# A change to a kernel

A Trainium2 kernel in raw Bass. Each change is traced through the code before it is run; then its result is given, and at the end why.

## The inputs

The reference program's inputs, by name, type and shape:

~~~text
L0_attn_x: float32 [16, 512, 256]
L0_attn_w_q: float32 [16, 256]
L0_attn_b_q: float32 [16]
L0_attn_w_k: float32 [16, 256]
L0_attn_b_k: float32 [16]
L0_ffn_weight: float32 [256, 256]
L1_attn_qkv_w: float32 [256, 768]
L1_attn_c1: float32 []
L1_attn_c2: float32 []
L1_attn_conv1_w: float32 [4, 1, 3]
L1_attn_gn_g: float32 [4]
L1_attn_gn_b: float32 [4]
L1_attn_conv2_w: float32 [1, 4, 3]
L1_attn_conv2_b: float32 [1]
L1_attn_ch_w1: float32 [256, 64]
L1_attn_ch_b1: float32 [64]
L1_attn_ch_w2: float32 [64, 256]
L1_attn_ch_b2: float32 [256]
L1_attn_proj_w: float32 [256, 256]
L1_attn_proj_b: float32 [256]
L1_ffn_shared_w1: float32 [512, 256]
L1_ffn_shared_w2: float32 [256, 512]
L1_ffn_expert_w1: float32 [8, 512, 256]
L1_ffn_expert_w2: float32 [8, 256, 512]
L1_ffn_router_w: float32 [8, 256]
L1_ffn_ln_gamma: float32 [256]
L1_ffn_ln_beta: float32 [256]
~~~

## The kernel

This version passes the check below. Parts that the changes do not touch are left out, as marked.

~~~python
import numpy as np
import concourse.bass as bass
from concourse import mybir
from contextlib import ExitStack
F32 = mybir.dt.float32
F32R = mybir.dt.float32r
F16 = mybir.dt.float16
BF16 = mybir.dt.bfloat16
I32 = mybir.dt.int32
ALU = mybir.AluOpType
ACT = mybir.ActivationFunctionType
AX = mybir.AxisListType
P = 128
B, SEQ, D = 16, 512, 256
TOK = B * SEQ
# ... lines 16 to 27 left out
SLOT = 256
NGT = SLOT // P
NF = TOK // SLOT - NE + 1
NHALF = (TOK + NE * (P - 1)) // P - NF * NGT
NPAIR = -(-NHALF // NGT)
# ... lines 33 to 37 left out
NLATE = NF - NEARLY
assert NEARLY <= -(-(BEARLY * SEQ - NE * (SLOT - 1)) // SLOT)
NG = NF + NPAIR
CAP = TOK + SLOT
ROWS = NE * CAP + SLOT
HREC, RREC = D + 1, D + 1
# ... lines 44 to 46 left out
NGR, NGB, NGS, NGY, NGI = 5, 4, 3, 4, 8
# ... lines 48 to 53 left out
PER = {
# ... lines 55 to 59 left out
    "qks": NT, "chw": 4, "Ml": 1, "x3": NT, "HTl": 2, "Sl": FC, "y": NT, "r": 2, "rg": 1, "rout": 8, "acc": 2, "rank": 1, "place": 3, "hid": 1,
        "gTr": 1, "gT": 1, "gTl": 1, "gnb": 1, "gup": FC, "gsilu": FC, "gSh": 1, "gSl": 1, "gdown": NGT, "gy": 1, "gx": 1,
    "gn": NGT,
}
def at(name, b, i=0):
    return PER[name] * b + i + 1
# ... lines 66 to 68 left out
def program(nc, t, ctx):
# ... lines 70 to 92 left out
    before = sb("before", [P, P], BF16)
# ... lines 94 to 97 left out
    mhalf = sb("mhalf", [P, 2 * NT])
# ... lines 99 to 101 left out
    wqk = sb("wqk", [P, DC, P])
    bqk = sb("bqk", [P, 1])
# ... lines 104 to 118 left out
    W0T = sb("W0T", [P, DC, D], F32R)
# ... lines 120 to 130 left out
    e2s = sb("e2s", [P, NE + 1, D])
# ... lines 132 to 153 left out
    bst = ring("bst", 4, [P, NT, 6])
    mv = ring("mv", 4, [P, NT, 2])
    rstd = ring("rstd", 4, [P, NT])
# ... lines 157 to 165 left out
    QS = ring("QS", 2, [P, GC, 6])
# ... lines 167 to 176 left out
    q_exi = sb("q_exi", [P, NF], I32)
    q_offi = sb("q_offi", [P, NF], I32)
    group_w = sb("group_w", [P, NF])
    group_first = sb("group_first", [P, NF])
# ... lines 181 to 214 left out
    S = ring("S", 2, [P, SEQ])
    Sh = sb("Sh", [P, FC, SEQ], F16)
    Sl = sb("Sl", [P, FC, SEQ], F16)
    R = ring("R", 2, [P, NT, RREC])
# ... lines 219 to 264 left out
    G_h = ring("G_h", NGR, [P, NGT, HREC])
    G_r = ring("G_r", NGR, [P, NGT, RREC])
    G_T = ring("G_T", NGB, [P, 2, DC, SLOT], F16)
    G_y = ring("G_y", NGY, [P, NGT, D])
# ... lines 269 to 309 left out
    m_z = sb("m_z", [P, NRUN])
    m_end = sb("m_end", [P, NRUN])
    m_rs = sb("m_rs", [P, NRUN + 1])
    m_d = sb("m_d", [P, NRUN])
    m_dd = sb("m_dd", [P, NRUN])
    m_ex = sb("m_ex", [P, NPAIR * NGT])
    m_e8 = sb("m_e8", [P, NPAIR * NGT])
    m_e16 = sb("m_e16", [P, NPAIR * NGT])
# ... lines 318 to 326 stand in the diff
    xv = t["x"].rearrange("(b j p) d -> b p j d", j=NT, p=P)
    xTv = t["xT"].rearrange("(c p) (b n) -> b p c n", p=P, n=SEQ)
    small = [
        (pw[:], t["pw"].rearrange("(c p) n -> p c n", p=P)),
        (wvT[:], t["wvT"].rearrange("(c p) n -> p c n", p=P)),
        (cw1[:], t["cw1"].rearrange("(c p) n -> p c n", p=P)),
        (cw2[:], t["cw2"]), (cb1[:], t["cb1"]), (cb2[:], t["cb2"]),
        (pb_row[:], t["pb"].to_broadcast([P, D])), (gam[:], t["gam"].to_broadcast([P, D])), (bet[:], t["bet"].to_broadcast([P, D])),
# ... lines 335 to 341 left out
    first = [(wqk[:], t["wqk"].rearrange("(c p) m -> p c m", p=P), "wqk"), (bqk[:], t["bqk"], "bqk"),
             (w0[:], t["w0"].rearrange("(c p) i -> p c i", p=P), "w0l"),
# ... lines 344 to 350 left out
    def half(w, j):
        return (w - NF) * NGT + j
    def tr_bank(w):
        return banks[0 if w < NSINGLE or w % 2 == 0 else 6]
    def up_bank(w, i):
        return banks[((1, 3), (4, 5))[w % 2][i]]
    def down_bank(w):
        return banks[2 if w < NSINGLE or w % 2 == 0 else 7]
    def before_in_bank(w):
# ... lines 360 to 365 stand in the diff
    h_flat = o_h[:].rearrange("p b c j -> p (b c j)")
    sq_flat = o_sq[:].rearrange("p b c j -> p (b c j)")
    A_flat = o_A[:].rearrange("p b c j -> p (b c j)")
    A_one = o_A[:, :, 0, :]
    NO = 27
    NROW = 4
    def sp_program():
        def load_x(b):
# ... lines 374 to 384 left out
        def load_e1(q):
# ... lines 386 to 388 left out
            if q == 1:
                sp.wait_ge(s["et0"], 1)
            elif q >= 2:
                sp.wait_ge(s["et1"], q)
                sp.wait_ge(s["dgm"], q)
            w = t["sw1"] if e == NE else t["ew1"][e]
            sp.dma_start(e1n[:], w.rearrange("(c p) n -> p c n", p=P)).then_inc(s["e0n"], 16)
        def load_e2(q):
# ... lines 397 to 399 left out
            if q >= 1:
                sp.wait_ge(s["et0"], q + 1)
# ... lines 402 to 416 left out
        def pad_rows():
            sp.wait_ge(s["vset"], 1)
# ... lines 419 to 422 left out
        def maxima(b):
            if not NROW <= b < B:
                return
            with nc.allow_non_contiguous_dma(reason="a column of each tile into one row"):
                for j in range(NT):
                    sp.wait_ge(s["max"], at("max", b, j))
                    sp.dma_start(Qs[96:97, j * P:(j + 1) * P].bitcast(F32), NM[b % 2][:, j:j + 1].bitcast(F32)).then_inc(s["nmd"], 16)
        sp.dma_start(wqk[:], first[0][1]).then_inc(s["wqk"], 16)
# ... lines 431 to 470 left out
        def gload(w):
            if not 0 <= w < NG:
# ... lines 473 to 484 left out
            if w == NF:
                sp.wait_ge(s["hpads"], 16 * NE)
                sp.wait_ge(s["mixed"], NMIX)
            if w >= NGR:
                sp.wait_ge(s["gTr"], at("gTr", w - NGR))
                sp.wait_ge(s["gid"], w - NGR + 1)
            if w < NF:
                o = sp.value_load(q_offi[0:1, w:w + 1], min_val=0, max_val=NE * CAP)
                row_of[w] = o
                sp.dma_start(G_h[w % NGR][:], hrec[bass.DynSlice(o, SLOT), :].rearrange("(p j) c -> p j c", p=P)).then_inc(s[f"gath{w % NGR}"], 16)
            else:
                for j in range(NGT):
                    o = sp.value_load(m_offi[0:1, half(w, j):half(w, j) + 1], min_val=0, max_val=NE * CAP)
                    row_of[w, j] = o
                    sp.dma_start(G_h[w % NGR][:, j, :], hrec[bass.DynSlice(o, P), :]).then_inc(s[f"gath{w % NGR}"], 16)
        def rload(w):
            if not 0 <= w < NG:
# ... lines 502 to 508 left out
            if w == NF:
                sp.wait_ge(s["rpads"], 16 * NE)
            if w >= NGR:
                sp.wait_ge(s["gx"], at("gx", w - NGR))
                sp.wait_ge(s["veg"], w - NGR + 1)
            if w < NF:
                sp.dma_start(G_r[w % NGR][:], rrec[bass.DynSlice(row_of[w], SLOT), :].rearrange("(p j) c -> p j c", p=P)).then_inc(s[f"gatr{w % NGR}"], 16)
            else:
                for j in range(NGT):
                    sp.dma_start(G_r[w % NGR][:, j, :], rrec[bass.DynSlice(row_of[w, j], P), :]).then_inc(s[f"gatr{w % NGR}"], 16)
# ... lines 519 to 527 left out
        for w in range(NEARLY):
            gload(w)
            if w < NGR:
                rload(w)
            elif w > NGR:
                rload(w - 1)
        rload(NEARLY - 1)
        for w in range(NEARLY, NG + 4):
# ... lines 536 to 541 left out
        for w in range(NG - NGY, NG):
            sp.wait_ge(s[f"out{w % NGY}"], 16 * NGT * (w // NGY + 1))
    def pe_program():
        def proj(b):
# ... lines 546 to 550 left out
            for c in range(DC):
                last = pe.matmul(banks[0][:], wqk[:, c, :], XT[:, c, :], start=c == 0, stop=c == DC - 1)
# ... lines 553 to 572 left out
        def scoreT(b, k):
# ... lines 574 to 577 left out
            else:
                pe.wait_ge(s["nmd"], 16 * NT * (b - NROW + 1))
# ... lines 580 to 608 left out
        def ffn(b, i):
            if not 0 <= b < B:
                return
            if b == 0 and i == 0:
                pe.wait_ge(s["W0T"], 1)
# ... lines 614 to 617 left out
            for j in (2 * i, 2 * i + 1):
                out = banks[3][:, j % 2 * D:(j % 2 + 1) * D]
                for c in range(DC):
                    pe.matmul(out, T1h[:, c, j * P:(j + 1) * P], W0T[:, c, :], start=c == 0, stop=False)
                    last = pe.matmul(out, T1l[:, c, j * P:(j + 1) * P], W0T[:, c, :], start=False, stop=c == DC - 1)
# ... lines 623 to 697 left out
        def nb(g):
# ... lines 699 to 701 left out
            if g >= 1:
                pe.wait_ge(s["e2s"], g + 2)
            if g == B // GB - 1:
                pe.wait_ge(s["guard"], 20)
# ... lines 706 to 738 left out
        def hT(b, k):
# ... lines 740 to 742 left out
            if b == 0:
                pe.wait_ge(s["guard"], 10)
# ... lines 745 to 814 left out
        def w0sum():
            pe.wait_ge(s["rest"], 1)
            pe.matmul(banks[2][:, 0:1], ones[:], wsum[:, 0:1], start=True, stop=True).then_inc(s["w0sum"], 1)
        def w0T():
# ... lines 819 to 822 left out
            last.then_inc(s["w0T"], 1)
# ... lines 824 to 834 left out
        def rest_gate():
            pe.wait_ge(s["tiny"], NTINY)
            pe.wait_ge(s["rest"], 9)
            pe.wait_ge(s["W0T"], 1)
            for c in range(DC):
                last = pe.matmul(banks[2][:, 0:NE], betc[:, c:c + 1].to_broadcast([P, P]), rw[:, c, :], start=c == 0, stop=c == DC - 1)
            last.then_inc(s["csum"], 1)
        def map_et0(q):
            if not 0 <= q < NMAP:
                return
            pe.wait_ge(s["m0"], 7 * q + 5)
            if q == 1:
                pe.wait_ge(s["e2s"], 1)
# ... lines 848 to 854 left out
            last.then_inc(s["et0"], 1)
        def map_et1(q):
            if not 0 <= q < NMAP:
                return
            pe.wait_ge(s["m1"], 5 * q + 5)
            if q == 1:
                pe.wait_ge(s["ET1"], 1)
            elif q >= 2:
                pe.wait_ge(s["ET0"], q + 1)
# ... lines 864 to 868 left out
            last.then_inc(s["et1"], 1)
        def map_dg(q):
            if not 0 <= q < NMAP:
                return
            pe.wait_ge(s["m1"], 5 * q + 5)
            if q < 2:
                pe.wait_ge(s["ET0"], q + 1)
            else:
                pe.wait_ge(s["ET1"], q + 1)
            for c in range(DC):
                last = pe.matmul(banks[6 if q < 2 else 2][:, c * P:(c + 1) * P], esc[:, 1, c:c + 1].to_broadcast([P, P]), ident[:], start=True, stop=True)
            last.then_inc(s["dgm"], 1)
# ... lines 881 to 889 left out
        def guard_max(w):
            pe.wait_ge(s["guard"], 10 * w + 1)
            if w == 0:
                pe.wait_ge(s["ET1"], 2)
            else:
                pe.wait_ge(s["e2s"], NMAP)
            pe.transpose(banks[2 if w else 7][0:1, 0:P], smax[:, NE + 1:NE + 2], ident[:]).then_inc(s["smaxT"], 1)
        def guard_bound(w):
            pe.wait_ge(s["guard"], 10 * w + 3)
            if w == 0:
                pe.wait_ge(s["e2s"], 2)
            pe.matmul(banks[2 if w else 6][:, 0:1], ones[0:1, :], tmp2[0:1, 4:5], start=True, stop=True).then_inc(s["sbound"], 1)
        def guard_bias(w):
            pe.wait_ge(s["guard"], 10 * w + 4)
            pe.wait_ge(s["ET0"], NMAP if w else 1)
# ... lines 905 to 912 left out
            last.then_inc(s["bias"], 1)
        pe.wait_ge(s["const"], NCONST)
        pe.wait_ge(s["vset"], 4)
        expert_of = {}
        def gTr(w):
            if not 0 <= w < NG:
                return
            pe.wait_ge(s[f"gath{w % NGR}"], gathered(w))
# ... lines 921 to 924 left out
            for c in range(DC):
                for j in range(NGT):
                    o = c * SLOT + j * P
                    last = pe.transpose(tr_bank(w)[:, o:o + P], G_h[w % NGR][:, j, c * P:(c + 1) * P], ident[:])
            last.then_inc(s["gTr"], 1)
        def gup(w, i):
            if not 0 <= w < NG:
                return
            f0 = 2 * i
            if f0 == 0:
                if w == 0:
                    pe.wait_ge(s["early"], NFIRST)
                    pe.wait_ge(s["guard"], 20)
                if w == NEARLY:
                    pe.wait_ge(s["sort"], NSORT)
                if w == NF:
                    pe.wait_ge(s["mixed"], NMIX)
                if w < NF:
                    expert_of[w, 0] = expert_of[w, 1] = bass.DynSlice(pe.value_load(q_exi[0:1, w:w + 1], min_val=0, max_val=NE - 1), 1)
                else:
                    for h in range(NGT):
                        expert_of[w, h] = bass.DynSlice(pe.value_load(m_exi[0:1, half(w, h):half(w, h) + 1], min_val=0, max_val=NE - 1), 1)
# ... lines 947 to 955 left out
            bk, gt = up_bank(w, i), G_T[w % NGB]
            for ff in (f0, f0 + 1):
                o = (ff - f0) * SLOT
                for a, b, e in [(0, SLOT, expert_of[w, 0])] if w < NF else [(j * P, (j + 1) * P, expert_of[w, j]) for j in range(NGT)]:
# ... lines 960 to 963 left out
        def gdown(w, j):
            if not 0 <= w < NG:
                return
            if j == 0:
                pe.wait_ge(s["gSl"], at("gSl", w))
            if j == 0:
                if before_in_bank(w) >= 0:
                    pe.wait_ge(s["gy"], at("gy", before_in_bank(w)))
                elif w > 0:
                    pe.wait_ge(s["y"], at("y", B - 1, 3))
# ... lines 974 to 980 stand in the diff
        w_row()
        w0sum()
        w_all()
        score(0, 0)
        score(0, 1)
        score(0, 2)
        w0T()
# ... lines 988 to 1399 left out
        gdown(11, 0)
        gdown(11, 1)
# ... lines 1402 to 1404 left out
        gdown(12, 0)
        gdown(12, 1)
# ... lines 1407 to 1410 left out
        gdown(13, 0)
        gdown(13, 1)
        for w in range(WLOOP, NG + 7):
# ... lines 1414 to 1416 left out
            gdown(w - 4, 0)
            gdown(w - 4, 1)
    def act_program():
        def qk(b):
# ... lines 1421 to 1425 left out
            act.activation(Qs[0:64, :], banks[0][0:64, :], ACT.Identity, bias=bqk[0:64, :])
            act.activation(Ks[0:64, :], banks[0][64:128, :], ACT.Identity, bias=bqk[64:128, :])
            act.activation(Qs[64:128, :], banks[0][0:64, :], ACT.Identity, bias=bqk[0:64, :]).then_inc(s["qkhi"], 1)
# ... lines 1429 to 1440 left out
        def x1c(b, j):
            if not 0 <= b < B:
                return
            act.wait_ge(s["mv0"], NT * b + j + 1)
            act.activation(X1[:, j, :], X1[:, j, :], ACT.Identity, bias=mv[0][:, j, 0:1], scale=-1.0).then_inc(s["x1c"], 1)
        def sq2(b, j):
# ... lines 1447 to 1451 left out
            if b >= 2 and j == 0:
                act.wait_ge(s["ve1"], b - 1)
            act.activation(junk2[:, j % 2, :], X2[b % NX2][:, j, :], ACT.Square, scale=D ** -0.5 / T_UP,
                           accum_out=SQ2[b % 2][:, j:j + 1]).then_inc(s["sq2"], 1)
        def x2s(b, j):
            if not 0 <= b < B:
                return
            if j == 0:
                act.wait_ge(s["rs1"], b + 1)
# ... lines 1461 to 1463 left out
        def sq3(b, j):
# ... lines 1465 to 1469 left out
            if b >= 2 and j == 0:
                act.wait_ge(s["ve2"], b - 1)
# ... lines 1472 to 1489 left out
        def gate_r(b):
# ... lines 1491 to 1495 left out
            act.activation(R1[:], banks[4][0:RED, 0:1], ACT.Relu, bias=cb1[:], scale=1.0 / (SEQ * T_UP)).then_inc(s["gate_r"], 1)
# ... lines 1497 to 1535 left out
        def hn(b, j):
            if not 0 <= b < B:
                return
            if j == 0:
                act.wait_ge(s["rs2"], b + 1)
# ... lines 1541 to 1543 left out
                if b < 2:
                    act.wait_ge(s["guard"], 10)
            act.activation(HN[b % 2][:, j, 0:D], X2[b % NX2][:, j, :], ACT.Copy, scale=R3[b % 4][:, 0, j:j + 1]).then_inc(s["hn"], 1)
        def HT_(b, k):
# ... lines 1548 to 1550 left out
            if b == B - 1:
                act.wait_ge(s["guard"], 20)
# ... lines 1553 to 1561 left out
        def silu(b, f):
# ... lines 1563 to 1567 left out
            act.activation(S[f % 2][:], banks[(7, 6)[f % 2]][:], ACT.Silu, bias=e1b[:, NE, f:f + 1],
# ... lines 1569 to 1576 left out
        def map_r0(q):
            if not 0 <= q < NMAP:
                return
            act.wait_ge(s["m0"], 7 * q + 3)
            for c in range(FC):
                last = act.activation(e1n[:, c, :], e1n[:, c, :], ACT.Identity, bias=rne[:, 0:1], scale=esr[:, 0, c:c + 1])
            last.then_inc(s["eround0"], 1)
        def map_r1(q):
            if not 0 <= q < NMAP:
                return
            act.wait_ge(s["m1"], 5 * q + 3)
            w = e2n if q else e2n0
            for c in range(DC):
                last = act.activation(w[:, c, :], w[:, c, :], ACT.Identity, bias=rne[:, 0:1], scale=esr[:, 1, c:c + 1])
            last.then_inc(s["eround1"], 1)
        def map_E0(q):
            if not 0 <= q < NMAP:
                return
            act.wait_ge(s["et0"], q + 1)
            b16 = banks[6 if q < 2 else 2][:].bitcast(F16)
            act.activation(E1T[:, expert(q), :, :], b16.rearrange("p (c m) -> p c m", m=FF), ACT.Copy).then_inc(s["ET0"], 1)
        def map_E1(q):
            if not 0 <= q < NMAP:
                return
            act.wait_ge(s["et1"], q + 1)
            b16 = banks[7 if q < 2 else 2][:].bitcast(F16)
            act.activation(E2T[:, expert(q), :, :], b16.rearrange("p (c m) -> p c m", m=D), ACT.Copy).then_inc(s["ET1"], 1)
        def map_s(q):
            if not 0 <= q < NMAP:
                return
            act.wait_ge(s["dgm"], q + 1)
            act.activation(e2s[:, expert(q), :], banks[6 if q < 2 else 2][:, 0:D], ACT.Copy).then_inc(s["e2s"], 1)
# ... lines 1609 to 1623 left out
        def W0T_():
            act.wait_ge(s["rest"], 8)
            for c in range(DC):
                last = act.activation(W0T[:, c, :], banks[2][:, c * D:(c + 1) * D], ACT.Identity, bias=tmp2[:, c:c + 1])
            last.then_inc(s["W0T"], 1)
        act.dma_start(bqk[:], first[1][1]).then_inc(s["bqk"], 16)
        act.dma_start(w0[:], first[2][1]).then_inc(s["w0l"], 16)
# ... lines 1631 to 1633 left out
        act.wait_ge(s["vset"], 1)
        act.activation(warm[:], warm[:], ACT.Exp)
        act.wait_ge(s["vset"], 4)
        def gT(w):
            if not 0 <= w < NG:
                return
            act.wait_ge(s["gTr"], at("gTr", w))
            if w >= NGB:
                act.wait_ge(s["gup"], at("gup", w - NGB, FC - 1))
            for c in range(DC):
                last = act.activation(G_T[w % NGB][:, 0, c, :], tr_bank(w)[:, c * SLOT:(c + 1) * SLOT], ACT.Copy, scale=gamc[:, c:c + 1])
            last.then_inc(s["gT"], 1)
        expert_of = {}
        def gsilu(w, i):
            if not 0 <= w < NG:
                return
            f0 = 2 * i
            if f0 == 0:
                if w == 0:
                    act.wait_ge(s["early"], NFIRST)
                    act.wait_ge(s["guard"], 20)
                if w == NEARLY:
                    act.wait_ge(s["sort"], NSORT)
                if w == NF:
                    act.wait_ge(s["mixed"], NMIX)
                if w < NF:
                    expert_of[w, 0] = expert_of[w, 1] = bass.DynSlice(act.value_load(q_exi[0:1, w:w + 1], min_val=0, max_val=NE - 1), 1)
                else:
                    for h in range(NGT):
                        expert_of[w, h] = bass.DynSlice(act.value_load(m_exi[0:1, half(w, h):half(w, h) + 1], min_val=0, max_val=NE - 1), 1)
# ... lines 1664 to 1669 left out
            for ff in (f0, f0 + 1):
                o = (ff - f0) * SLOT
                for a, b, e in [(0, SLOT, expert_of[w, 0])] if w < NF else [(j * P, (j + 1) * P, expert_of[w, j]) for j in range(NGT)]:
                    last = act.activation(G_S[w % NGS][:, ff, a:b], bk[:, o + a:o + b], ACT.Silu, bias=e1b[:, e, ff], scale=e1s[:, e, ff])
                last.then_inc(s["gsilu"], 1)
        def gSh(w):
            if not 0 <= w < NG:
                return
            act.wait_ge(s["gsilu"], at("gsilu", w, FC - 1))
            if w >= NGB:
                act.wait_ge(s["gdown"], at("gdown", w - NGB, NGT - 1))
            elif w < NGB - 1:
                act.wait_ge(s["r"], at("r", B - 5 + w, 1))
            else:
                act.wait_ge(s["x3"], at("x3", B - 1, NT - 1))
# ... lines 1685 to 1691 stand in the diff
            act.activation(yj, yj, ACT.Identity, bias=gnb4[w % 4][:, j:j + 1], scale=rstd[w % 4][:, j:j + 1]).then_inc(s["gn"], 1)
        qk(0)
        map_r0(0)
        nmr_(0)
        W0T_()
        exp(0, 0)
        exp(0, 1)
# ... lines 1699 to 2092 left out
    def dve_program():
        def mv_(b, j):
            if not 0 <= b < B:
                return
            dve.wait_ge(s["bn0"], NT * b + j + 1)
            if b >= 1:
                dve.wait_ge(s["ve0"], b)
                dve.wait_ge(s["x1c"], at("x1c", b - 1, j))
            dve.bn_aggr(mv[0][:, j, :], bst[0][:, j, :]).then_inc(s["mv0"], 1)
        def ve0(b):
            if not 0 <= b < B:
                return
            dve.wait_ge(s["mv0"], NT * (b + 1))
            if b >= 1:
                dve.wait_ge(s["ve1"], b)
            dve.tensor_scalar(rstd[0][:], mv[0][:, :, 1], LN_EPS / T_UP ** 2, LN_EPS * LN_EPS / T_UP ** 2, ALU.mult, ALU.add).then_inc(s["ve0"], 1)
        def ve1(b):
# ... lines 2110 to 2112 left out
            dve.wait_ge(s["ve0"], b + 1)
            if b >= 1:
                dve.wait_ge(s["rs1"], b)
            dve.tensor_tensor(rstd[1][:], SQ2[b % 2][:], rstd[0][:], ALU.add).then_inc(s["ve1"], 1)
        def ve2(b):
# ... lines 2118 to 2120 left out
            if b >= 2:
                dve.wait_ge(s["rs2"], b - 1)
            dve.tensor_scalar(V3[b % 2][:, 0], SQ3[b % 2][:], 1.0 + LN_EPS, LN_EPS * LN_EPS * T_UP ** 2, ALU.mult, ALU.add)
            dve.tensor_scalar(V3[b % 2][:, 1], SQ3[b % 2][:], LN_EPS * T_UP ** 2, None, ALU.add).then_inc(s["ve2"], 1)
        def qklo(b):
# ... lines 2126 to 2129 left out
            dve.scalar_tensor_tensor(Ks[64:96, :], banks[0][64:96, :], bqk[64:96, :], Ks[0:32, :].bitcast(F32),
                                     ALU.add, ALU.subtract).then_inc(s["qklo"], 1)
# ... lines 2132 to 2146 left out
        def x1(b, i):
# ... lines 2148 to 2153 left out
            dve.scalar_tensor_tensor(X1[:, i, :], banks[(1, 0)[i % 2]][:, 0:D], RI[b % 2][:, i:i + 1], X[b % 2][:, i, 0:D],
                                     ALU.mult, ALU.subtract).then_inc(s["x1"], 1)
        def bn0(b, j):
# ... lines 2157 to 2159 left out
            if b >= 1:
                dve.wait_ge(s["mv0"], NT * (b - 1) + j + 1)
            dve.bn_stats(bst[0][:, j, :], X1[:, j, :]).then_inc(s["bn0"], 1)
        def T1l_(b, c):
# ... lines 2164 to 2166 left out
            dve.tensor_tensor(T1l[:, c, :], banks[3][:], T1h[:, c, :].bitcast(F32), ALU.subtract).then_inc(s["T1l"], 1)
# ... lines 2168 to 2186 left out
        def TTl_(b, c):
# ... lines 2188 to 2190 left out
            dve.tensor_tensor(TTl[:, c, :], banks[3][:], TTh[:, c, :], ALU.subtract).then_inc(s["TTl"], 1)
        def qks(b, j):
# ... lines 2193 to 2198 left out
            dve.bn_stats(QS[g % 2][:, col, :], banks[(5, 5, 4, 5)[j]][:]).then_inc(s["qks"], 1)
# ... lines 2200 to 2217 left out
        def Ml_(b):
# ... lines 2219 to 2221 left out
            dve.tensor_tensor(Ml[:, :, 0:D], banks[4][:].rearrange("p (m n) -> p m n", m=DC), Mh[:, :, 0:D],
                              ALU.subtract).then_inc(s["Ml"], 1)
# ... lines 2224 to 2233 left out
        def HTl_(b, k):
# ... lines 2235 to 2237 left out
            dve.scalar_tensor_tensor(ht(b)[:, 1, k, :], banks[6 + k][:], gamc[:, k:k + 1], ht(b)[:, 0, k, :], ALU.mult,
                                     ALU.subtract).then_inc(s["HTl"], 1)
# ... lines 2240 to 2272 left out
        def Sl_(b, f):
# ... lines 2274 to 2276 left out
            dve.scalar_tensor_tensor(Sl[:, f, :], S[f % 2][:], sdn[:, 0:1], Sh[:, f, :], ALU.mult, ALU.subtract).then_inc(s["Sl"], 1)
# ... lines 2278 to 2298 left out
        def rg(b):
# ... lines 2300 to 2302 left out
            dve.wait_ge(s["rs2"], b + 1)
# ... lines 2304 to 2308 left out
        def ode(g, k):
            if not 0 <= g < B // GB:
                return
            st = QS[g % 2][:].rearrange("p n (h f) -> p n h f", h=2)
# ... lines 2313 to 2528 left out
        def map0(q, k):
# ... lines 2530 to 2532 left out
            if k == 0:
                if q >= 1:
                    dve.wait_ge(s["m0"], 7 * q)
                dve.wait_ge(s["e0n"], 16 * (q + 1))
                ins = dve.tensor_reduce(sc, e1n[:], AX.X, ALU.add, apply_absolute_value=True)
            elif k == 1:
                dve.wait_ge(s["m0"], 7 * q + 1)
                ins = dve.tensor_scalar(sc, sc, 1.0 / D, 1e-5, ALU.mult, ALU.max)
            elif k == 2:
                dve.wait_ge(s["m0"], 7 * q + 2)
                ins = dve.reciprocal(rs, sc)
            elif k == 3:
                dve.wait_ge(s["eround0"], q + 1)
                ins = dve.tensor_scalar(e1n[:], e1n[:], RNE + 1.0, RNE, ALU.min, ALU.subtract)
            elif k == 4:
                dve.wait_ge(s["m0"], 7 * q + 4)
# ... lines 2549 to 2555 left out
            ins.then_inc(s["m0"], 1)
        def map1(q, k):
# ... lines 2558 to 2561 left out
            if k == 0:
                if q >= 1:
                    dve.wait_ge(s["m1"], 5 * q)
                    dve.wait_ge(s["dgm"], q)
                dve.wait_ge(s["e1n"], 16 * (q + 1))
                ins = dve.tensor_reduce(sc, w[:], AX.X, ALU.add, apply_absolute_value=True)
            elif k == 1:
                dve.wait_ge(s["m1"], 5 * q + 1)
                ins = dve.tensor_scalar(sc, sc, 1.0 / FF, 1e-5, ALU.mult, ALU.max)
            elif k == 2:
                dve.wait_ge(s["m1"], 5 * q + 2)
                ins = dve.reciprocal(rs, sc)
            elif k == 3:
                dve.wait_ge(s["eround1"], q + 1)
                ins = dve.tensor_scalar(w[:], w[:], RNE + 1.0, RNE, ALU.min, ALU.subtract)
            else:
                dve.wait_ge(s["m1"], 5 * q + 4)
                ins = dve.tensor_scalar(wq, w[:], -1.0, None, ALU.max)
            ins.then_inc(s["m1"], 1)
# ... lines 2581 to 2586 left out
        def guard(w, k):
            es = slice(0, NE) if w else slice(NE, NE + 1)
            bk = banks[2 if w else 6]
            if 10 * w + k >= 1:
                dve.wait_ge(s["guard"], 10 * w + k)
            if k == 0:
                dve.wait_ge(s["m0"], 7 * NMAP if w else 7)
                ins = dve.tensor_reduce(smax[:, NE + 1:NE + 2], smax[:, es], AX.X, ALU.max)
            elif k == 1:
                dve.wait_ge(s["smaxT"], w + 1)
# ... lines 2597 to 2599 left out
            elif k == 3:
                dve.wait_ge(s["sbound"], w + 1)
# ... lines 2602 to 2608 left out
            elif k == 7:
                ins = dve.tensor_scalar(e2s[:, es], e2s[:, es], sup[:, w:w + 1], None, ALU.mult)
            elif k == 8:
                dve.wait_ge(s["bias"], w + 1)
# ... lines 2613 to 2616 left out
            ins.then_inc(s["guard"], 1)
# ... lines 2618 to 2660 left out
        def rest(k):
# ... lines 2662 to 2665 left out
            if k == 0:
                dve.wait_ge(s["w0l"], 16)
                ins = dve.tensor_reduce(wsum[:, 0:1], w0[:], AX.XY, ALU.add, apply_absolute_value=True)
            elif k == 1:
                dve.wait_ge(s["w0sum"], 1)
# ... lines 2671 to 2677 left out
            elif k == 5:
                ins = dve.tensor_scalar(w0[:], w0[:], RNE, None, ALU.subtract)
            elif k == 6:
                dve.wait_ge(s["w0T"], 1)
# ... lines 2682 to 2687 left out
            elif k == 9:
                ins = dve.tensor_tensor(q, q, kk, ALU.subtract)
# ... lines 2690 to 2692 left out
            elif k == 11:
                ins = dve.scalar_tensor_tensor(l[:, :, :, 0], both, w_up[:], h[:, :, :, 0], ALU.mult, ALU.subtract)
            elif k == 12:
                ins = dve.tensor_scalar(h[:, :, :, 1], q, w_up[:], None, ALU.mult)
            elif k == 13:
                ins = dve.scalar_tensor_tensor(l[:, :, :, 1], q, w_up[:], h[:, :, :, 1], ALU.mult, ALU.subtract)
# ... lines 2699 to 2703 left out
            elif k in (16, 17):
                if k == 16:
                    dve.wait_ge(s["wsc"], NWSC)
                ins = dve.tensor_scalar(pw[:, k - 16, :], pw[:, k - 16, :], tmp2[:, k - 14:k - 13], m_up[:], ALU.subtract, ALU.mult)
# ... lines 2708 to 2711 left out
            elif k == 20:
                ins = dve.tensor_scalar(pb_row[:], pb_row[:], tmp2[:, 6:7], T_UP, ALU.subtract, ALU.mult)
            elif k == 21:
                dve.wait_ge(s["csum"], 1)
# ... lines 2716 to 2733 left out
            elif k in (33, 35):
                ins = dve.tensor_tensor(rw[:], rw[:], RW3[:, :, (k - 33) // 2, :], ALU.subtract)
# ... lines 2736 to 2757 left out
            elif k == 48:
                ins = dve.tensor_tensor(bet16[:, :, 1], betc[:], bet16[:, :, 0], ALU.subtract)
# ... lines 2760 to 2767 left out
        dve.memset(rpad0[:, D:D + 1], LN_EPS).then_inc(s["vset"], 1)
        dve.memset(Qs[:].bitcast(F32), 0.0)
        dve.memset(Ks[:].bitcast(F32), 0.0).then_inc(s["vset"], 1)
        dve.wait_ge(s["vset"], 2)
# ... lines 2772 to 2774 left out
        dve.wait_ge(s["const"], NCONST)
        dve.tensor_copy(identr[:], ident[:])
        dve.wait_ge(s["wqk"], 16)
        dve.tensor_scalar(wqk[:, :, 0:64], wqk[:, :, 0:64], QK ** -0.5, None, ALU.mult).then_inc(s["vset"], 1)
        dve.wait_ge(s["bqk"], 16)
        dve.tensor_scalar(bqk[0:64, :], bqk[0:64, :], QK ** -0.5, None, ALU.mult).then_inc(s["vset"], 1)
        expert_of = {}
        def gy(w):
            if not 0 <= w < NG:
                return
            if w == 0:
                dve.wait_ge(s["early"], NFIRST)
            if w == NEARLY:
                dve.wait_ge(s["sort"], NSORT)
            if w == NF:
                dve.wait_ge(s["mixed"], NMIX)
            if w < NF:
                expert_of[w, 0] = bass.DynSlice(dve.value_load(q_exi[0:1, w:w + 1], min_val=0, max_val=NE - 1), 1)
# ... lines 2793 to 2798 stand in the diff
            sums = down_bank(w)[:].rearrange("p (j d) -> p j d", j=NGT)
            if w < NF:
                last = dve.tensor_tensor(G_y[w % NGY][:], sums, e2s[:, expert_of[w, 0], :].to_broadcast([P, NGT, D]), ALU.mult)
            else:
                for j in range(NGT):
# ... lines 2804 to 2836 stand in the diff
            dve.wait_ge(s["gT"], at("gT", w))
            for c in range(DC):
                last = dve.scalar_tensor_tensor(G_T[w % NGB][:, 1, c, :], tr_bank(w)[:, c * SLOT:(c + 1) * SLOT], gamc[:, c:c + 1],
                                                G_T[w % NGB][:, 0, c, :], ALU.mult, ALU.subtract)
            last.then_inc(s["gTl"], 1)
        def gSl(w):
            if not 0 <= w < NG:
                return
            dve.wait_ge(s["gSh"], at("gSh", w))
            dve.scalar_tensor_tensor(G_Sl[w % NGB], G_S[w % NGS][:], sdn[:, 1:2], G_Sh[w % NGB], ALU.mult, ALU.subtract).then_inc(s["gSl"], 1)
# ... lines 2847 to 2903 left out
        bn0(0, 0)
# ... lines 2905 to 2911 left out
        bn0(0, 1)
# ... lines 2913 to 2920 left out
        bn0(0, 2)
# ... lines 2922 to 2926 left out
        bn0(0, 3)
# ... lines 2928 to 2957 left out
        ve0(0)
# ... lines 2959 to 2961 left out
        ve1(0)
# ... lines 2963 to 2967 left out
        bn0(1, 0)
# ... lines 2969 to 2972 left out
        bn0(1, 1)
        bn0(1, 2)
# ... lines 2975 to 2984 left out
        bn0(1, 3)
# ... lines 2986 to 2990 left out
        ve0(1)
# ... lines 2992 to 3006 left out
        ve1(1)
        guard(0, 0)
# ... lines 3009 to 3012 left out
        bn0(2, 0)
# ... lines 3014 to 3017 left out
        bn0(2, 1)
        map0(2, 0)
        mv_(2, 1)
        bn0(2, 2)
# ... lines 3022 to 3026 left out
        bn0(2, 3)
# ... lines 3028 to 3030 left out
        guard(0, 1)
        x2p(1)
        T1l_(2, 0)
        guard(0, 2)
# ... lines 3035 to 3039 left out
        guard(0, 3)
# ... lines 3041 to 3047 left out
        guard(0, 4)
# ... lines 3049 to 3056 left out
        guard(0, 5)
# ... lines 3058 to 3065 left out
        ve0(2)
        ve1(2)
# ... lines 3068 to 3071 left out
        guard(0, 6)
        map0(2, 4)
        guard(0, 7)
# ... lines 3075 to 3090 left out
        bn0(3, 0)
        ode(0, 24)
        map0(2, 5)
        bn0(3, 1)
# ... lines 3095 to 3097 left out
        guard(0, 8)
# ... lines 3099 to 3102 left out
        bn0(3, 2)
        guard(0, 9)
# ... lines 3105 to 3113 left out
        bn0(3, 3)
# ... lines 3115 to 3117 left out
        ve2(0)
# ... lines 3119 to 3527 left out
        guard(1, 6)
        TTl_(15, 0)
        place(12, 2)
        guard(1, 7)
# ... lines 3532 to 3535 left out
        guard(1, 8)
# ... lines 3537 to 3545 left out
        guard(1, 9)
# ... lines 3547 to 3609 left out
        ve2(14)
# ... lines 3611 to 3625 left out
        ve2(15)
# ... lines 3627 to 3803 left out
        mix(10)
        for w in range(WLOOP, NG + 7):
            gbn(w - 7, 0)
            gbn(w - 7, 1)
            gmv(w - 7, 0)
            gTl(w - 2)
            gmv(w - 7, 1)
# ... lines 3811 to 3818 stand in the diff
                return
            pool.wait_ge(s["ve1"], b + 1)
            if b >= 2:
                pool.wait_ge(s["x2s"], at("x2s", b - 2, 3))
            pool.tensor_tensor(R2[b % 2][:], rstd[1][:], mhalf[:, 0:NT], ALU.pow).then_inc(s["rs1"], 1)
        def power2(b):
            if not 0 <= b < B:
                return
            pool.wait_ge(s["ve2"], b + 1)
# ... lines 3828 to 3830 left out
            pool.tensor_tensor(R3[b % 4][:].rearrange("p k j -> p (k j)"), V3[b % 2][:].rearrange("p k j -> p (k j)"), mhalf[:],
                               ALU.pow).then_inc(s["rs2"], 1)
        def gnr(g):
# ... lines 3834 to 3836 left out
            pool.tensor_tensor(o_rs[:], o_rs[:], mhalf[:, 0:2 * GB], ALU.pow).then_inc(s["gnr"], 1)
        def hid(b):
# ... lines 3839 to 3842 left out
            else:
                pool.wait_ge(s["guard"], 10)
# ... lines 3845 to 3861 left out
        def step(ins):
            ins.then_inc(s["const"], 1)
            n[0] += 1
            pool.wait_ge(s["const"], n[0])
        n = [0]
        for m, v in ((ident, 0.0), (ident16, 0.0), (identb, 0.0), (maskb, 0.0), (maskbT, 0.0), (ones, 1.0), (onesb, 1.0),
                     (before, 0.0), (from_prev, 0.0), (from_next, 0.0), (edge_prev, 0.0), (edge_next, 0.0),
                     (mhalf, -0.5)):
# ... lines 3870 to 3887 left out
        pool.iota(group_w[:].bitcast(I32), pattern=[[1, NF]], base=0, channel_multiplier=0)
        pool.iota(half_w[:].bitcast(I32), pattern=[[1, NPAIR * NGT]], base=NF * NGT, channel_multiplier=0)
        pool.iota(expert_first[:].bitcast(I32), pattern=[[CAP, NE]], base=0, channel_multiplier=0)
        step(pool.iota(group_first[:].bitcast(I32), pattern=[[SLOT, NF]], base=0, channel_multiplier=0))
# ... lines 3892 to 3894 left out
        step(pool.tensor_copy(group_first[:], group_first[:].bitcast(I32)))
        step(pool.tensor_copy(ebase[:], expert_first[:]))
        assert n[0] == NCONST
        def gid_(w):
            if not 0 <= w < NG:
                return
            pool.wait_ge(s[f"gath{w % NGR}"], gathered(w))
# ... lines 3902 to 3909 stand in the diff
            pool.tensor_tensor(r_, r_, mhalf[:, 0:NGT], ALU.pow).then_inc(s["rsg"], 1)
# ... lines 3911 to 3917 stand in the diff
        power1(0)
        power1(1)
        power1(2)
        gnr(0)
        hid(0)
        power2(0)
        power1(3)
        power2(1)
# ... lines 3926 to 4008 left out
        scatter(0, 0)
        gpower(2)
        scatter(0, 1)
        scatter(1, 0)
        scatter(1, 1)
# ... lines 4014 to 4021 left out
        scatter(2, 0)
        scatter(2, 1)
        rsc(14, 0)
        rsc(14, 1)
        scatter(3, 0)
        gid_(10)
        scatter(4, 0)
        scatter(3, 1)
# ... lines 4030 to 4032 left out
        scatter(4, 1)
# ... lines 4034 to 4036 left out
        scatter(5, 0)
        rsc(15, 0)
        scatter(5, 1)
        rsc(15, 1)
        rsc(15, 2)
        scatter(6, 0)
        gpower(7)
        scatter(6, 1)
        gpower(8)
        scatter(7, 0)
        gid_(13)
        scatter(7, 1)
        rsc(15, 3)
        gpower(9)
        scatter(8, 0)
        scatter(8, 1)
        gpower(10)
        scatter(9, 0)
        scatter(9, 1)
        scatter(10, 0)
        gpower(11)
        gid_(14)
        scatter(10, 1)
        scatter(11, 0)
        gpower(12)
# ... lines 4062 to 4071 stand in the diff
    pe_program()
    act_program()
    dve_program()
    pool_program()
def kernel(**inputs):
    import concourse.bacc as bacc
    from concourse.bass_utils import run_bass_kernel_spmd
    a = {k: np.ascontiguousarray(v) for k, v in inputs.items()}
    x = a["L0_attn_x"].reshape(TOK, D)
    wqk = np.zeros((D, 4, 32), x.dtype)
    bqk = np.zeros((4, 32, 1), x.dtype)
    for s, (w, b) in enumerate([("w_q", "b_q")] * 2 + [("w_k", "b_k")] * 2):
        rows = slice(s % 2 * QK, s % 2 * QK + QK)
        wqk[:, s, rows] = a["L0_attn_" + w].T
        bqk[s, rows, 0] = a["L0_attn_" + b]
    wall = a["L1_attn_qkv_w"]
    arrays = {
        "x": x, "xT": np.ascontiguousarray(x.T), "wqk": wqk.reshape(D, P), "bqk": bqk.reshape(P, 1),
# ... lines 4090 to 4107 left out
~~~

## The check

Each version is built for the chip and then run in the instruction-level simulator with its race detector on. The run must end, and the outputs must be finite and agree with the reference within bounds. A version can fail by a data race, a semaphore race, a deadlock, NaN or inf, wrong values, a read of memory that it has not written, or a refusal by the build. The simulator fills memory that was never written with NaN and refuses most reads of bytes that still belong to an earlier tile.

## Change 1, to the kernel above

~~~diff
--- before.py
+++ after.py
@@ -318,9 +318,9 @@
     m_off = sb("m_off", [P, NPAIR * NGT])
     names = (
         "X0 X1 XT wall small tiny zero hrec0 hrec1 rrec0 rrec1 e0n e1n gath0 gath1 gath2 gath3 gath4 gatr0 gatr1 gatr2 gatr3 gatr4 hpads rpads gid out0 out1 out2 out3 "
-        "const pset vset rest w0sum w0T W0T m0 m1 eround0 eround1 et0 et1 ET0 ET1 dgm e2s guard smaxT sbound "
+        "const vset rest w0sum w0T W0T m0 m1 eround0 eround1 et0 et1 ET0 ET1 dgm e2s guard smaxT sbound "
         "ode nb gn1 gn2 nb2 osum gnr oexp oexp2 "
-        "nmd bn0 bng mv0 mvg ve0 ve1 ve2 veg rs1 rs2 rsg csum bias padrow wqk bqk w0l "
+        "nmd bn0 bng mv0 mvg ve0 ve1 ve2 veg rs1 rs2 rsg gnl lastd csum bias wqk bqk w0l "
         "early sort mixed wsc wscT wscB mscB "
     ).split() + list(PER)
     s = {n: ctx.enter_context(nc.semaphore(n)) for n in names}
@@ -360,6 +360,11 @@
         if w < NSINGLE or w % 2 == 0:
             return w - 1 if w <= NSINGLE else w - 2
         return w - 2 if w - 2 >= NSINGLE else -1
+    def scaled(w):
+        return NGT * (w + 1) if w < NF else NGT * NF + w - NF + 1
+    LAST = NG - 1
+    def last_bank(j):
+        return (down_bank(LAST), tr_bank(LAST))[j][:, 0:D]
     def gathered(w):
         return sum(16 if v < NF else 16 * NGT for v in range(w % NGR, w + 1, NGR))
     GW = GB * CH * NT
@@ -974,7 +979,7 @@
                 else:
                     pe.wait_ge(s["ode"], NO * (B // GB))
             for k, (f, x) in enumerate([(f, x) for f in range(FC) for x in (G_Sh, G_Sl)]):
-                last = pe.matmul(down_bank(w)[:, j * D:(j + 1) * D], x[w % NGB][:, f, j * P:(j + 1) * P],
+                last = pe.matmul((last_bank(j) if w == LAST else down_bank(w)[:, j * D:(j + 1) * D]), x[w % NGB][:, f, j * P:(j + 1) * P],
                                  E2T[:, expert_of[w, j], f, :], start=k == 0, stop=k == 2 * FC - 1)
             last.then_inc(s["gdown"], 1)
         proj(0)
@@ -1685,7 +1690,7 @@
                 act.wait_ge(s["u"], at("u", B - 1, 1))
             act.activation(G_Sh[w % NGB], G_S[w % NGS][:], ACT.Copy, scale=sdn[:, 1:2]).then_inc(s["gSh"], 1)
         def gn(w, j):
-            if not 0 <= w < NG:
+            if not 0 <= w < LAST or w >= NF and j:
                 return
             act.wait_ge(s["gnb"], at("gnb", w))
             yj = G_y[w % NGY][:, j, :]
@@ -2793,6 +2798,8 @@
             else:
                 for h in range(NGT):
                     expert_of[w, h] = bass.DynSlice(dve.value_load(m_exi[0:1, half(w, h):half(w, h) + 1], min_val=0, max_val=NE - 1), 1)
+            if w == LAST:
+                return
             dve.wait_ge(s["gdown"], at("gdown", w, NGT - 1))
             if w >= NGY:
                 dve.wait_ge(s[f"out{w % NGY}"], 16 * NGT * (w // NGY))
@@ -2804,33 +2811,63 @@
                     last = dve.tensor_tensor(G_y[w % NGY][:, j:j + 1, :], sums[:, j:j + 1, :], e2s[:, expert_of[w, j], :], ALU.mult)
             last.then_inc(s["gy"], 1)
         def gx(w):
-            if not 0 <= w < NG:
+            if not 0 <= w < LAST:
                 return
             dve.wait_ge(s["gy"], at("gy", w))
             dve.wait_ge(s[f"gatr{w % NGR}"], gathered(w))
             dve.tensor_tensor(G_y[w % NGY][:], G_y[w % NGY][:], G_r[w % NGR][:, :, 0:D], ALU.add).then_inc(s["gx"], 1)
         def gbn(w, j):
-            if not 0 <= w < NG:
+            if not 0 <= w < LAST:
                 return
             dve.wait_ge(s["gx"], at("gx", w))
             dve.bn_stats(bst[w % 4][:, j, :], G_y[w % NGY][:, j, :]).then_inc(s["bng"], 1)
         def gmv(w, j):
-            if not 0 <= w < NG:
+            if not 0 <= w < LAST:
                 return
             dve.wait_ge(s["bng"], NGT * w + j + 1)
             dve.bn_aggr(mv[w % 4][:, j, :], bst[w % 4][:, j, :]).then_inc(s["mvg"], 1)
         def gve(w):
-            if not 0 <= w < NG:
+            if not 0 <= w < LAST:
                 return
             dve.wait_ge(s["mvg"], NGT * (w + 1))
             if w >= 4:
-                dve.wait_ge(s["gn"], at("gn", w - 4, NGT - 1))
+                dve.wait_ge(s["gn"], scaled(w - 4))
+            if w - 4 >= NF:
+                dve.wait_ge(s["gnl"], w - 4 - NF + 1)
             dve.tensor_tensor(rstd[w % 4][:, 0:NGT], mv[w % 4][:, 0:NGT, 1], G_r[w % NGR][:, :, D], ALU.add).then_inc(s["veg"], 1)
         def gnb_(w):
-            if not 0 <= w < NG:
+            if not 0 <= w < LAST:
                 return
             dve.wait_ge(s["rsg"], w + 1)
             dve.scalar_tensor_tensor(gnb4[w % 4][:], mv[w % 4][:, 0:NGT, 0], -1.0, rstd[w % 4][:, 0:NGT], ALU.mult, ALU.mult).then_inc(s["gnb"], 1)
+        def gnl(w):
+            if not NF <= w < LAST:
+                return
+            dve.wait_ge(s["rsg"], w + 1)
+            yj = G_y[w % NGY][:, 1, :]
+            dve.tensor_scalar(yj, yj, mv[w % 4][:, 1, 0:1], rstd[w % 4][:, 1:2], ALU.subtract, ALU.mult).then_inc(s["gnl"], 1)
+        def last_sums(j):
+            y, m, st = G_y[LAST % NGY][:, j:j + 1, :], mv[LAST % 4][:, j, :], bst[LAST % 4][:, j, :]
+            v = rstd[LAST % 4][:, j:j + 1]
+            if j == 0:
+                dve.wait_ge(s[f"out{LAST % NGY}"], 16 * NGT * (LAST // NGY))
+                dve.wait_ge(s[f"gatr{LAST % NGR}"], gathered(LAST))
+                dve.wait_ge(s["gn"], scaled(LAST - 4))
+                dve.wait_ge(s["gnl"], LAST - 4 - NF + 1)
+            dve.wait_ge(s["gdown"], at("gdown", LAST, j))
+            dve.tensor_tensor(y, last_bank(j)[:, None, :], e2s[:, expert_of[LAST, j], :], ALU.mult).then_inc(s["lastd"], 1)
+            dve.wait_ge(s["lastd"], 5 * j + 1)
+            dve.tensor_tensor(y, y, G_r[LAST % NGR][:, j:j + 1, 0:D], ALU.add).then_inc(s["lastd"], 1)
+            dve.wait_ge(s["lastd"], 5 * j + 2)
+            dve.bn_stats(st, y[:, 0, :]).then_inc(s["lastd"], 1)
+            dve.wait_ge(s["lastd"], 5 * j + 3)
+            dve.bn_aggr(m, st).then_inc(s["lastd"], 1)
+            dve.wait_ge(s["lastd"], 5 * j + 4)
+            dve.tensor_tensor(v, m[:, 1:2], G_r[LAST % NGR][:, j, D:D + 1], ALU.add).then_inc(s["lastd"], 1)
+        def last_scale(j):
+            dve.wait_ge(s["rsg"], LAST + 1 + j)
+            yj = G_y[LAST % NGY][:, j, :]
+            dve.tensor_scalar(yj, yj, mv[LAST % 4][:, j, 0:1], rstd[LAST % 4][:, j:j + 1], ALU.subtract, ALU.mult).then_inc(s["lastd"], 1)
         def gTl(w):
             if not 0 <= w < NG:
                 return
@@ -3811,8 +3848,14 @@
             gve(w - 7)
             gSl(w - 5)
             gy(w - 6)
+            if w - 6 == LAST:
+                last_sums(0)
             gnb_(w - 7)
+            gnl(w - 7)
             gx(w - 6)
+        last_sums(1)
+        last_scale(0)
+        last_scale(1)
     def pool_program():
         def power1(b):
             if not 0 <= b < B:
@@ -3902,8 +3945,12 @@
             if w >= NGI:
                 pool.wait_ge(s[f"out{w % NGY}"], 16 * NGT * ((w - NGI) // NGY + 1))
             pool.tensor_copy(Gid[w % NGI][:], G_h[w % NGR][:, :, D].bitcast(I32)).then_inc(s["gid"], 1)
+        def last_power(j):
+            pool.wait_ge(s["lastd"], 5 * j + 5)
+            r_ = rstd[LAST % 4][:, j:j + 1]
+            pool.tensor_tensor(r_, r_, mhalf[:, 0:1], ALU.pow).then_inc(s["rsg"], 1)
         def gpower(w):
-            if not 0 <= w < NG:
+            if not 0 <= w < LAST:
                 return
             pool.wait_ge(s["veg"], w + 1)
             r_ = rstd[w % 4][:, 0:NGT]
@@ -3911,7 +3958,14 @@
         def scatter(w, j):
             if not 0 <= w < NG:
                 return
-            pool.wait_ge(s["gn"], at("gn", w, j))
+            if w == LAST:
+                pool.wait_ge(s["lastd"], 10 + j + 1)
+            elif w < NF:
+                pool.wait_ge(s["gn"], at("gn", w, j))
+            elif j == 0:
+                pool.wait_ge(s["gn"], scaled(w))
+            else:
+                pool.wait_ge(s["gnl"], w - NF + 1)
             pool.wait_ge(s["gid"], w + 1)
             pool.indirect_dma_start(t["out"], bass.IndirectOffsetOnAxis(Gid[w % NGI][:, j:j + 1], 0),
                                     G_y[w % NGY][:, j, :], None, bounds_check=TOK - 1, oob_is_err=False).then_inc(s[f"out{w % NGY}"], 16)
@@ -4062,10 +4116,18 @@
         scatter(11, 1)
         gid_(15)
         for w in range(WLOOP, NG + 7):
+            if w - 6 == LAST:
+                break
+            if w - 5 == LAST:
+                last_power(0)
             scatter(w - 6, 0)
+            if w - 5 == LAST:
+                last_power(1)
             gpower(w - 5)
             scatter(w - 6, 1)
             gid_(w - 2)
+        scatter(LAST, 0)
+        scatter(LAST, 1)
     NFIRST = 10
     NCONST, NREST, NSORT, NMIX, NWSC = 7, 50, 11, 11, 17
     sp_program()
~~~

### Trace

1. The hunks, in order.
 - Names: `pset` and `padrow` go, `gnl` and `lastd` come.
 - Helpers: `scaled(w)`, `LAST = NG - 1`, and `last_bank(j)`, which is the down bank for j=0 and the transpose bank for j=1, columns 0:D.
 - PE `gdown`: group LAST writes `last_bank(j)`.
 - ACT `gn`: skipped for LAST, and for j=1 when w >= NF.
 - DVE `gy`: for LAST it only loads the experts.
 - DVE `gx, gbn, gmv, gve, gnb_`: stop before LAST. `gve` waits `scaled(w-4)` and `gnl`.
 - DVE new: `gnl`, `last_sums`, `last_scale`, on G_y, mv, rstd, bst.
 - DVE tail: calls placed at w-6 == LAST and after the loop.
 - Pool: `last_power`, `gpower` bound, `scatter` waits, loop tail with a break.

2. Names. Two go and two come, so the semaphore count is unchanged. No printed line uses `pset` or `padrow`. Uses in left-out lines cannot be judged.

3. Count of `gn`. For w < NF there are two increments per group, and `scaled(w)` = 2(w+1) equals the old at("gn", w, 1). For w >= NF there is one each: 2·NF + (w-NF+1). At w=NF that is 2NF+1, the first late increment. Scatter for w < NF still waits 2w+j+1. `gnl` counts 1 at w=NF, and its waits use w-NF+1, w being the group whose `gnl` they wait for. The counts agree.

4. Can `gnl(w)` read early? It waits `rsg` >= w+1. That is `gpower(w)`, behind `veg`, `mvg`, `bng` and `gx`, so y, mv and rstd have landed. It computes (y-mean)·rstd, the same as y·rstd + (-mean·rstd). Both pointer scalars are [P,1] and share one dtype (fp32), as the Trainium skill (DVE scalar operands) requires of two in one instruction. ACT touches only column block j=0, so the halves are disjoint.

5. Does a later group overwrite what `gnl(w-4)` reads? `gy(w)` waits `out{w%NGY}` >= 32·(w//4), which includes scatter(w-4,1), and that waits `gnl`. `gbn` and `gmv` of w follow `gx` and `gy`. `gve` also waits `gnl` directly. For LAST, `last_sums(0)` opens with the same `out` wait plus `gn` and `gnl`. The older readers of bst and mv stand behind `gn` through `gnb`, `rsg`, `veg` and `mvg`. Closed.

6. PSUM. `gdown(LAST,0)` writes the down bank after `gy` of `before_in_bank(LAST)` = LAST-2, which is a normal `gy`. `gdown(LAST,1)` writes the transpose bank, 0 or 6. Are its readers `gT(LAST)` and `gTl(LAST)` finished? The wait for `gSl(LAST)` stands behind `gSh`, `gsilu` and `gup(LAST)`. `gSl(LAST)` is issued on DVE three iterations after `gTl(LAST)` (w-5 against w-2), and its producer chain passes ACT after `gT(LAST)`. The Trainium skill's PSUM page calls the ScalarE and VectorE queues strict FIFO. The waits inside `gup` are left out, but it consumes both halves of G_T. No printed transpose follows `gTr(LAST)`, and the up banks are 1, 3, 4, 5.

7. Does DVE reading half 0 collide with PE writing half 1? Half 0 is in bank 2 or 7 and half 1 in bank 0 or 6, so the banks differ. `start=k == 0` clears the has_written bits of a bank in which nothing else accumulates. At j=1 DVE waits at("gdown", LAST, 1). `gdown` still increments twice per group.

8. Operands of `last_sums`. y is [P,1,D], `last_bank(j)[:, None, :]` is [P,1,D], and the e2s slice is [P,1,D] with a one-wide DynSlice. One input is PSUM. The variance add uses three [P,1] views. `expert_of[LAST, j]` is loaded by `gy(LAST)` just before, and its early return comes after the loads. G_r[LAST] is covered by `gatr` = gathered(LAST), and no later rload reuses it; the highest `gx` that rload needs is NG-6.

9. Count of `lastd`. `last_sums(0)` gives 1..5 with waits 1,2,3,4. `last_sums(1)` gives 6..10 with waits 6,7,8,9. `last_power` waits 5 and 10. `last_scale` gives 11 and 12, and scatter waits 11 and 12. `rsg` has LAST increments from `gpower(0..LAST-1)`, then LAST+1 and LAST+2, and `last_scale(j)` waits LAST+1+j. Correct.

10. Can `rsg` be met by the wrong increment? `last_power(0)` depends on `lastd`, and `last_sums(0)` is issued before `gnb_(NG-2)`, which waits `rsg` >= LAST. So `last_power(0)` may raise `rsg` with no semaphore between it and `gpower(NG-2)`. Both are on Pool, `gpower(NG-2)` first, and each works all 128 partitions. The skill says cores may run ahead, but completion requires all eight cores, and each core does its shares in order, so instruction N completes no later than N+1. Closed by that per-core order.

11. Deadlock at the tail, DVE at w=NG+5: `gbn/gmv/gve(NG-2)`, load, `last_sums(0)`, `gnb_(NG-2)`, `gnl(NG-2)`. At w=NG+6 every call returns. Then `last_sums(1)`, `last_scale(0)`, `last_scale(1)`.
 Pool at NG+3: scatter(NG-3,0), `gpower(NG-2)`, scatter(NG-3,1). At NG+4: `last_power(0)`, scatter(NG-2,0), `last_power(1)`, scatter(NG-2,1). It breaks at NG+5, then runs both LAST scatters.
 - `last_sums(0)` needs scatter(NG-5), which Pool issues at NG+1. Between its halves stands `gpower(NG-4)`, which needs `gve(NG-4)` at DVE NG+3, earlier.
 - scatter(NG-3,1) needs `gnl(NG-3)` at DVE NG+4, before `last_sums(0)`.
 - scatter(NG-2,0) needs `gn(NG-2,0)`, so `gnb_(NG-2)`, which follows `last_sums(0)` and needs only `gpower(NG-2)`, already past.
 - `last_power(1)` needs `last_sums(1)`, which needs only PE.
 No cycle.

12. Middle trip, group w late: `gy(w)` at iteration w+6 needs scatter(w-4,1), and that needs `gnl(w-4)` at iteration w+3. Pool's preceding `gpower(w-3)` needs `gve(w-3)` at w+4. Both are earlier.

13. Coverage of outputs. Pool's loop reaches scatter(NG-2) at NG+4, and LAST follows. `gid_(LAST)` runs at NG+1. SP's final `out` waits still total 32 per group. Nothing is dropped or doubled.

14. Forecast. No fault follows from the printed lines. The riskiest new access is the PE write of half 1 into the transpose bank, closed by `pe.wait_ge(s["gSl"], at("gSl", w))` behind the readers of that bank. Residual doubt lies in left-out uses of removed names or of `gn`, and in how the detector treats the `rsg` increments. A pass is expected.

Verdict before the run: it passes the check (chance of passing: 86 in 100).

### Result

The version passed the check. It also gave the right result on a Trainium2 chip.

## Why change 1 passed

A near version failed with a data race:

~~~text
PsumBankConflict: PSUM bank conflict (core 0): DVE READ(bank7) and the earlier PE WRITE(bank7) both use PSUM bank 7, partitions 0-31, and nothing orders them: the earlier instruction is PE instruction #4959 and engine DVE is only synchronized with PE instructions through #4951.
Prior Instruction I-10780 :  PE Matmult out=[dt.float32@bank7_set+256:[[512, 128], [1, 256]]] in=[dt.float16@E2T_90_set:R[PE_tmp_10777][[9216, 128], [1, 256]], dt.float16@split0_271_set+1920:[[2048, 128], [1, 128]]] start_tensor_calc=False stop_tensor_calc=True tile_size=(128, 128) tile_position=(0, 0)  update:S[gdown]++1
[cut]
~~~

From that version to this one:

~~~diff
--- before.py
+++ after.py
@@ -364,4 +364,6 @@
         return NGT * (w + 1) if w < NF else NGT * NF + w - NF + 1
     LAST = NG - 1
+    def last_bank(j):
+        return (down_bank(LAST), tr_bank(LAST))[j][:, 0:D]
     def gathered(w):
         return sum(16 if v < NF else 16 * NGT for v in range(w % NGR, w + 1, NGR))
@@ -978,5 +980,5 @@
                     pe.wait_ge(s["ode"], NO * (B // GB))
             for k, (f, x) in enumerate([(f, x) for f in range(FC) for x in (G_Sh, G_Sl)]):
-                last = pe.matmul(down_bank(w)[:, j * D:(j + 1) * D], x[w % NGB][:, f, j * P:(j + 1) * P],
+                last = pe.matmul((last_bank(j) if w == LAST else down_bank(w)[:, j * D:(j + 1) * D]), x[w % NGB][:, f, j * P:(j + 1) * P],
                                  E2T[:, expert_of[w, j], f, :], start=k == 0, stop=k == 2 * FC - 1)
             last.then_inc(s["gdown"], 1)
@@ -2854,6 +2856,5 @@
                 dve.wait_ge(s["gnl"], LAST - 4 - NF + 1)
             dve.wait_ge(s["gdown"], at("gdown", LAST, j))
-            sums = down_bank(LAST)[:].rearrange("p (j d) -> p j d", j=NGT)[:, j:j + 1, :]
-            dve.tensor_tensor(y, sums, e2s[:, expert_of[LAST, j], :], ALU.mult).then_inc(s["lastd"], 1)
+            dve.tensor_tensor(y, last_bank(j)[:, None, :], e2s[:, expert_of[LAST, j], :], ALU.mult).then_inc(s["lastd"], 1)
             dve.wait_ge(s["lastd"], 5 * j + 1)
             dve.tensor_tensor(y, y, G_r[LAST % NGR][:, j:j + 1, 0:D], ALU.add).then_inc(s["lastd"], 1)
~~~

The easiest place to break is the last group. DVE now starts on half 0 at `at("gdown", LAST, 0)`, while PE may still be writing half 1. `last_bank(j)` keeps this right: half 0 goes to `down_bank(LAST)` and half 1 to `tr_bank(LAST)`. PE writes through it and DVE reads through it.

The near version kept both halves in `down_bank`. Its message names a DVE read of bank 7 against the PE matmult at `bank7_set+256`, which is half 1's columns. That is PE #4959, with DVE synchronized only through #4951, likely the end of half 0. The columns are disjoint, but the conflict goes by bank. That rule stands in the message and in the Trainium skill's PSUM page (one bank and 32-partition quadrant, two engines). Ordinary groups also share the bank between halves, but `gy` waits `at("gdown", w, NGT - 1)` before reading.

Bank 7 means that LAST is odd and at least NSINGLE, so half 1 now uses bank 6. Its last printed users are `gT(LAST)` and `gTl(LAST)`. `gTl(LAST)` waits for `gT(LAST)` and precedes `gSl(LAST)` on DVE's FIFO queue, and `gdown(LAST, 0)` waits for `gSl`. DVE reads bank 6 only after `at("gdown", LAST, 1)`.

The trace in hindsight. Step 7 decided it: it asked whether the DVE read of half 0 meets the PE write of half 1, and closed it by the different banks. Step 6 closed the other side, the reuse of the transpose bank. Recounted: `lastd` reaches 12, `rsg` reaches LAST + 2, `last_sums(0)` runs on DVE at w = NG+5, and Pool breaks there after `last_power(1)` at NG+4. Step 6 leaned partly on waits left out of `gup`; the `gSl` chain holds without them. Step 2 left uses of removed names open. The result settles that, and also step 10's doubt on how the detector takes the `rsg` increments. The chip run gave the right result, but one run does not exclude rare timing.

To carry over. When a reader's wait is moved from the end of a PSUM group to its first half, check that the half still being written lies in another bank, and that the borrowed bank's last readers finish before the first write.
